# A change to a kernel

A Trainium2 kernel in raw Bass. Each change is traced through the code before it is run; then its result is given, and at the end why.

## The kernel

This version passes the check below.

~~~python
import concourse.bass as bass
from concourse import mybir
from contextlib import ExitStack
F32 = mybir.dt.float32
I32 = mybir.dt.int32
U32 = mybir.dt.uint32
ALU = mybir.AluOpType
ACT = mybir.ActivationFunctionType
def build_tower(nc, dense_ctx, ids, tables, W_top1, b_top1, W_top2, b_top2, W_top3, out):
    P = 128
    B, NF = ids.shape
    D = tables[0].shape[1]
    ND = dense_ctx.shape[1]
    NPAIR = NF * (NF - 1) // 2
    NZ, H1 = W_top1.shape
    H2 = W_top2.shape[1]
    assert D == P and B % P == 0 and NZ == NPAIR + ND and NF <= 32
    NT = B // P
    SLOTS = 2
    FP = 32
    SG = P // FP
    NG = P // SG
    TPB = 512 // P
    FGROUPS = [(f, min(TPB, NF - f)) for f in range(0, NF, TPB)]
    MGROUPS = [(m, min(TPB, NF - m)) for m in range(1, NF, TPB)]
    NFG, NMG = len(FGROUPS), len(MGROUPS)
    GPB = TPB
    NGB = NG // GPB
    KZ = [(k, min(P, NZ - k)) for k in range(0, NZ, P)]
    C1, C2 = H1 // P, H2 // P
    NB_ROWS = 2 * C2 + C1
    HC1 = C1 // 2
    assert HC1 == 2 and C2 == 2 and NT % SLOTS == 0 and NGB % 2 == 0
    with ExitStack() as ctx:
        def sb(name, shape, dt=F32):
            return ctx.enter_context(nc.sbuf_tensor(name, shape, dt))
        def psum(name, shape):
            return ctx.enter_context(nc.psum_tensor(name, shape, F32))
        def sem(name):
            return ctx.enter_context(nc.semaphore(name))
        idx = sb("idx", [P, NT, NF], I32)
        rows = sb("rows", [P, SLOTS, NF, D])
        cols = sb("cols", [P, SLOTS, P, FP])
        gram = sb("gram", [P, SLOTS, NF, NG])
        z = sb("z", [NG, SLOTS, SG, NZ])
        zT = sb("zT", [P, len(KZ), P])
        h1T = sb("h1T", [P, C1, P])
        h2T = sb("h2T", [P, C2, P])
        y = sb("y", [1, NT, NG, SG])
        w1 = sb("w1", [P, len(KZ), H1])
        w2 = sb("w2", [P, C1, H2])
        small_rows = sb("small_rows", [NB_ROWS, P])
        small = sb("small", [P, NB_ROWS])
        ident = sb("ident", [P, P])
        ps_cols = [psum(f"ps_cols{i}", [P, TPB, P]) for i in range(2)]
        ps_gram = [psum(f"ps_gram{i}", [P, GPB, P]) for i in range(2)]
        ps_pick = [psum(f"ps_pick{i}", [P, TPB, P]) for i in range(2)]
        ps_z = psum("ps_z", [P, 4, P])
        ps_h = psum("ps_h", [P, 4, P])
        bank_of = [ps_h, ps_z]
        ids_in = sem("ids_in")
        w1_in = sem("w1_in")
        w2_in = sem("w2_in")
        small_in = sem("small_in")
        dense_in = [sem(f"dense_in{s}") for s in range(SLOTS)]
        ident_zero = sem("ident_zero")
        ident_ready = sem("ident_ready")
        pad_ready = sem("pad_ready")
        rows_in = [[sem(f"rows_in{s}_{k}") for k in range(NFG)] for s in range(SLOTS)]
        small_turned = sem("small_turned")
        small_ready = sem("small_ready")
        rows_turned = sem("rows_turned")
        cols_ready = [sem("cols_ready_dve"), sem("cols_ready_act")]
        gram_made = sem("gram_made")
        gram_ready = [sem("gram_ready_dve"), sem("gram_ready_act")]
        gram_turned = sem("gram_turned")
        z_ready = [sem("z_ready_dve"), sem("z_ready_act")]
        z_turned = sem("z_turned")
        zT_ready = sem("zT_ready")
        h1_made = sem("h1_made")
        h1_ready = [sem("h1_ready_dve"), sem("h1_ready_act")]
        h2_made = sem("h2_made")
        h2_ready = [sem("h2_ready_dve"), sem("h2_ready_act")]
        y_made = sem("y_made")
        y_ready = sem("y_ready")
        out_done = sem("out_done")
        w3_col = C1 + C2
        block = ctx.enter_context(nc.Block())
        @block.sync
        def _(sp):
            sp.dma_start(idx[:], ids.rearrange("(t p) f -> p t f", p=P)).then_inc(ids_in, 16)
            sp.dma_start(small_rows[0:C1, :], b_top1.rearrange("(c p) -> c p", p=P)).then_inc(small_in, 16)
            sp.dma_start(small_rows[C1:C1 + C2, :], b_top2.rearrange("(c p) -> c p", p=P)).then_inc(small_in, 16)
            sp.dma_start(small_rows[w3_col:w3_col + C2, :],
                         W_top3.rearrange("(c p) one -> c (p one)", p=P)).then_inc(small_in, 16)
            nfull = NZ // P
            sp.dma_start(w1[:, 0:nfull, :],
                         W_top1[0:nfull * P, :].rearrange("(k p) o -> p k o", p=P)).then_inc(w1_in, 16)
            sp.dma_start(w1[0:NZ - nfull * P, nfull, :], W_top1[nfull * P:NZ, :]).then_inc(w1_in, 16)
            sp.dma_start(w2[:], W_top2.rearrange("(k p) o -> p k o", p=P)).then_inc(w2_in, 16)
            dense = dense_ctx.rearrange("(t g s) d -> t g s d", t=NT, s=SG)
            for t in range(NT):
                if t >= SLOTS:
                    sp.wait_ge(z_turned, t - SLOTS + 1)
                sp.dma_start(z[:, t % SLOTS, :, NPAIR:NZ], dense[t]).then_inc(dense_in[t % SLOTS], 16)
            sp.wait_ge(y_ready, NT)
            sp.dma_start(out.rearrange("b one -> one b"), y[:].rearrange("p t g s -> p (t g s)")).then_inc(out_done, 16)
            sp.wait_ge(out_done, 16)
        @block.gpsimd
        def _(pool):
            nc.gpsimd.memset(ident[:], 0.0).then_inc(ident_zero, 1)
            pool.wait_ge(ident_zero, 1)
            nc.gpsimd.affine_select(out=ident[:], in_=ident[:], compare_op=ALU.not_equal, fill=1.0, base=0,
                                    pattern=[[-1, P]], channel_multiplier=1).then_inc(ident_ready, 1)
            pool.wait_ge(ids_in, 16)
            for t in range(NT):
                for k, (f0, nf) in enumerate(FGROUPS):
                    if t >= SLOTS:
                        pool.wait_ge(rows_turned, NFG * (t - SLOTS) + k + 1)
                    for f in range(f0, f0 + nf):
                        nc.gpsimd.indirect_dma_start(
                            out=rows[:, t % SLOTS, f, :], out_offset=None, in_=tables[f],
                            in_offset=bass.IndirectOffsetOnAxis(ap=idx[:, t, f:f + 1].bitcast(U32), axis=0),
                        ).then_inc(rows_in[t % SLOTS][k], 16)
        @block.tensor
        def _(pe):
            pe.wait_ge(ident_ready, 1)
            pe.wait_ge(small_in, 48)
            nc.tensor.transpose(ps_z[:, 0, 0:NB_ROWS], small_rows[:, :],
                                ident[0:NB_ROWS, 0:NB_ROWS]).then_inc(small_turned, 1)
            pe.wait_ge(small_ready, 1)
            pe.wait_ge(pad_ready, 1)
            pe.wait_ge(w1_in, 32)
            pe.wait_ge(w2_in, 16)
            for pair in range(NT // SLOTS):
                for slot in range(SLOTS):
                    t = pair * SLOTS + slot
                    for k, (f0, nf) in enumerate(FGROUPS):
                        q = slot * NFG + k
                        pe.wait_ge(rows_in[slot][k], pair * (16 * nf) + 16 * nf)
                        pe.wait_ge(cols_ready[q % 2], pair * NFG + q // 2)
                        for j in range(nf):
                            last = nc.tensor.transpose(ps_cols[q % 2][:, j, :], rows[:, slot, f0 + j, :], ident[:])
                        last.then_inc(rows_turned, 1)
                    for e in range(2):
                        done = [q for q in range((slot + 1) * NFG) if q % 2 == e]
                        pe.wait_ge(cols_ready[e], pair * NFG + len(done))
                    for gb in range(NGB):
                        pe.wait_ge(gram_ready[gb % 2], t * (NGB // 2) + gb // 2)
                        for j in range(GPB):
                            s0 = (gb * GPB + j) * SG
                            group = cols[:, slot, s0:s0 + SG, :]
                            last = nc.tensor.matmul(
                                ps_gram[gb % 2][:, j, 0:SG * NF].rearrange("p (s m) -> p s m", s=SG),
                                group.rearrange("p s f -> p (s f)"), group[:, :, 0:NF], start=True, stop=True)
                        last.then_inc(gram_made, 1)
                    for e in range(2):
                        pe.wait_ge(gram_ready[e], t * (NGB // 2) + NGB // 2)
                    for k, (m0, nm) in enumerate(MGROUPS):
                        q = slot * NMG + k
                        pe.wait_ge(z_ready[q % 2], pair * NMG + q // 2)
                        for j in range(nm):
                            last = nc.tensor.transpose(ps_pick[q % 2][0:NG, j, :], gram[:, slot, m0 + j, :], ident[:])
                        last.then_inc(gram_turned, 1)
                    for e in range(2):
                        done = [q for q in range((slot + 1) * NMG) if q % 2 == e]
                        pe.wait_ge(z_ready[e], pair * NMG + len(done))
                    pe.wait_ge(dense_in[slot], pair * 16 + 16)
                    pe.wait_ge(y_ready, t)
                    for k, (k0, nk) in enumerate(KZ):
                        for s in range(SG):
                            last = nc.tensor.transpose(ps_z[0:nk, k, s * NG:(s + 1) * NG],
                                                       z[:, slot, s, k0:k0 + nk], ident[0:NG, 0:NG])
                    last.then_inc(z_turned, 1)
                    pe.wait_ge(zT_ready, t * 1 + 1)
                    for c in range(C1):
                        for k, (k0, nk) in enumerate(KZ):
                            last = nc.tensor.matmul(bank_of[c // HC1][:, c % HC1, :], w1[0:nk, k, c * P:(c + 1) * P], zT[0:nk, k, :],
                                                    start=(k == 0), stop=(k == len(KZ) - 1))
                        if c % HC1 == HC1 - 1:
                            last.then_inc(h1_made, 1)
                    for e in range(2):
                        pe.wait_ge(h1_ready[e], t + 1)
                    for c in range(C2):
                        for k in range(C1):
                            last = nc.tensor.matmul(bank_of[c][:, HC1, :], w2[:, k, c * P:(c + 1) * P], h1T[:, k, :],
                                                    start=(k == 0), stop=(k == C1 - 1))
                        last.then_inc(h2_made, 1)
                    for e in range(2):
                        pe.wait_ge(h2_ready[e], t + 1)
                    for k in range(C2):
                        last = nc.tensor.matmul(ps_z[0:1, 3, :], small[:, w3_col + k:w3_col + k + 1], h2T[:, k, :],
                                                start=(k == 0), stop=(k == C2 - 1))
                    last.then_inc(y_made, 1)
        def copies(eng, e, copy, relu, pair, slot):
            t = pair * SLOTS + slot
            for k, (f0, nf) in enumerate(FGROUPS):
                q = slot * NFG + k
                if q % 2 == e:
                    eng.wait_ge(rows_turned, pair * (SLOTS * NFG) + q + 1)
                    copy(cols[:, slot, :, f0:f0 + nf].rearrange("p b f -> p f b"),
                         ps_cols[e][:, 0:nf, :]).then_inc(cols_ready[e], 1)
            for gb in range(e, NGB, 2):
                eng.wait_ge(gram_made, t * NGB + gb + 1)
                for s in range(SG):
                    quad = slice(s * FP, (s + 1) * FP)
                    last = copy(gram[quad, slot, :, gb * GPB:(gb + 1) * GPB].rearrange("p m g -> p g m"),
                                ps_gram[e][quad, :, s * NF:(s + 1) * NF])
                last.then_inc(gram_ready[e], 1)
            for k, (m0, nm) in enumerate(MGROUPS):
                q = slot * NMG + k
                if q % 2 == e:
                    eng.wait_ge(gram_turned, pair * (SLOTS * NMG) + q + 1)
                    for j in range(nm):
                        m = m0 + j
                        last = copy(z[:, slot, :, m * (m - 1) // 2:m * (m + 1) // 2],
                                    ps_pick[e][0:NG, j, :].rearrange("p (s n) -> p s n", s=SG)[:, :, 0:m])
                    last.then_inc(z_ready[e], 1)
            if e == 0:
                eng.wait_ge(z_turned, t + 1)
                copy(zT[:, 0:NZ // P, :], ps_z[:, 0:NZ // P, :])
                copy(zT[0:NZ % P, NZ // P, :], ps_z[0:NZ % P, NZ // P, :]).then_inc(zT_ready, 1)
            eng.wait_ge(h1_made, t * 2 + e + 1)
            for j in range(HC1):
                c = e * HC1 + j
                last = relu(h1T[:, c, :], bank_of[e][:, j, :], small[:, c:c + 1])
            last.then_inc(h1_ready[e], 1)
            eng.wait_ge(h2_made, t * 2 + e + 1)
            relu(h2T[:, e, :], bank_of[e][:, HC1, :], small[:, C1 + e:C1 + e + 1]).then_inc(h2_ready[e], 1)
        @block.vector
        def _(dve):
            nc.vector.memset(cols[:, :, :, NF:FP], 0.0).then_inc(pad_ready, 1)
            dve.wait_ge(small_turned, 1)
            nc.vector.tensor_copy(small[:], ps_z[:, 0, 0:NB_ROWS]).then_inc(small_ready, 1)
            dve.wait_ge(small_ready, 1)
            def relu(o, i, bias):
                return nc.vector.tensor_scalar(o, i, bias, 0.0, ALU.add, ALU.max)
            with dve.Fori(0, NT // SLOTS) as pair:
                for slot in range(SLOTS):
                    copies(dve, 0, nc.vector.tensor_copy, relu, pair, slot)
        @block.scalar
        def _(act):
            act.wait_ge(small_ready, 1)
            def relu(o, i, bias):
                return nc.scalar.activation(o, i, ACT.Relu, bias=bias)
            with act.Fori(0, NT // SLOTS) as pair:
                for slot in range(SLOTS):
                    t = pair * SLOTS + slot
                    copies(act, 1, nc.scalar.copy, relu, pair, slot)
                    act.wait_ge(y_made, t + 1)
                    nc.scalar.copy(y[:, bass.ds(t, 1), :, :].rearrange("p t g s -> p (t s) g"),
                                   ps_z[0:1, 3, :].rearrange("p (s g) -> p s g", s=SG)).then_inc(y_ready, 1)
N_TABLES = 27
INPUTS = (["dense_ctx", "ids"] + [f"tbl_{i}" for i in range(N_TABLES)]
          + ["W_top1", "b_top1", "W_top2", "b_top2", "W_top3"])
def kernel(**inputs):
    import numpy as np
    import concourse.bacc as bacc
    from concourse.bass_utils import run_bass_kernel_spmd
    nc = bacc.Bacc("TRN2", target_bir_lowering=False, num_devices=1)
    arrays, args = {}, {}
    for name in INPUTS:
        a = np.ascontiguousarray(inputs[name])
        arrays[f"in_{name}"] = a
        args[name] = nc.dram_tensor(f"in_{name}", a.shape, mybir.dt.from_np(a.dtype), kind="ExternalInput").ap()
    out = nc.dram_tensor("out_y", (arrays["in_ids"].shape[0], 1), F32, kind="ExternalOutput").ap()
    build_tower(nc, args["dense_ctx"], args["ids"], [args[f"tbl_{i}"] for i in range(N_TABLES)],
                args["W_top1"], args["b_top1"], args["W_top2"], args["b_top2"], args["W_top3"], out)
    r = run_bass_kernel_spmd(nc, [arrays], core_ids=[0])
    return r.results[0]["out_y"]
~~~

## The check

Each version is built for the chip and then run in the instruction-level simulator with its race detector on. The run must end, and the outputs must be finite and agree with the reference within bounds. A version can fail by a data race, a semaphore race, a deadlock, NaN or inf, wrong values, a read of memory that it has not written, or a refusal by the build. The simulator fills memory that was never written with NaN and refuses most reads of bytes that still belong to an earlier tile. The race detector takes semaphore waits and drains, with what follows from them, as order. Queue order serves between TensorE's matmuls and transposes, except in the row-tile case below; on another engine it does not order a compute instruction's write after an earlier compute instruction's read, whatever the distance. It also counts as data races, when nothing orders them, two engines on one PSUM bank and 32-partition quadrant, reads included; two matmuls from different row tiles of one tiling mode into one bank and quadrant; and two Pool instructions in which different Q7 cores both read or both write the same 16 partitions, the cores being counted from each operand's start partition. A wait on an engine's compute instruction covers its earlier compute instructions. Most reads of SBUF or PSUM bytes last written under another tensor's name are refused, padding included.

## Change 1, to the kernel above

~~~diff
--- before.py
+++ after.py
@@ -6,6 +6,17 @@
 U32 = mybir.dt.uint32
 ALU = mybir.AluOpType
 ACT = mybir.ActivationFunctionType
+def arithmetic_runs(features, longest):
+    runs, i = [], 0
+    while i < len(features):
+        n, step = 1, 1
+        if i + 1 < len(features):
+            step = features[i + 1] - features[i]
+            while n < longest and i + n < len(features) and features[i + n] - features[i + n - 1] == step:
+                n += 1
+        runs.append((features[i], step, n))
+        i += n
+    return runs
 def build_tower(nc, dense_ctx, ids, tables, W_top1, b_top1, W_top2, b_top2, W_top3, out):
     P = 128
     B, NF = ids.shape
@@ -14,23 +25,84 @@
     NPAIR = NF * (NF - 1) // 2
     NZ, H1 = W_top1.shape
     H2 = W_top2.shape[1]
-    assert D == P and B % P == 0 and NZ == NPAIR + ND and NF <= 32
     NT = B // P
+    PAIR = 2
+    NPR = NT // PAIR
     SLOTS = 2
     FP = 32
     SG = P // FP
     NG = P // SG
     TPB = 512 // P
-    FGROUPS = [(f, min(TPB, NF - f)) for f in range(0, NF, TPB)]
-    MGROUPS = [(m, min(TPB, NF - m)) for m in range(1, NF, TPB)]
-    NFG, NMG = len(FGROUPS), len(MGROUPS)
-    GPB = TPB
-    NGB = NG // GPB
     KZ = [(k, min(P, NZ - k)) for k in range(0, NZ, P)]
+    LASTK = len(KZ) - 1
     C1, C2 = H1 // P, H2 // P
+    HC1 = C1 // 2
     NB_ROWS = 2 * C2 + C1
-    HC1 = C1 // 2
-    assert HC1 == 2 and C2 == 2 and NT % SLOTS == 0 and NGB % 2 == 0
+    w3_col = C1 + C2
+    assert D == P and B == NT * P and NT % PAIR == 0 and NZ == NPAIR + ND and NF <= FP
+    assert HC1 == 2 and C2 == 2
+    ONE_HOT = [13, 14, 15, 16, 22]
+    TP = 125
+    RPP = [tables[f].shape[0] // TP for f in ONE_HOT]
+    assert all(tables[f].shape[0] == TP * r for f, r in zip(ONE_HOT, RPP))
+    MAXR = max(RPP)
+    GATHERED = [f for f in range(NF) if f not in ONE_HOT]
+    LAST_PARTS = [(1, 16), (16, 24), (24, NF)]
+    PARTS = [[(1, NF)]] * (NT - 1) + [LAST_PARTS]
+    RUNS = [r for m0, m1 in [(0, 16), (16, 24), (24, NF)]
+            for r in arithmetic_runs([f for f in GATHERED if m0 <= f < m1], TPB)]
+    NR = len(RUNS)
+    def runs_below(m):
+        return sum(f0 < m for f0, _, _ in RUNS)
+    def groups_per_bank(part):
+        return min(512 // (SG * (part[1] - part[0])), NG // 2)
+    ORDER = []
+    def tile_stages(t, between):
+        made, stages = 0, []
+        for part in PARTS[t]:
+            need = runs_below(part[1])
+            while made < need:
+                stages.append(("turn", t, made))
+                made += 1
+            stages.append(("products", t, part))
+            stages.append(("pick", t, part))
+            if part[1] == NF and part[0] == 1:
+                stages += [("pairs", t, (0, LASTK + 1)), ("layer1", t, (0, LASTK + 1))]
+            elif part[1] == 24:
+                stages += [("pairs", t, (0, LASTK)), ("layer1", t, (0, LASTK))]
+            elif part[1] == NF:
+                stages += [("pairs", t, (LASTK, LASTK + 1)), ("layer1", t, (LASTK, LASTK + 1))]
+        stages.append(("rest", t, None))
+        for at, stage in sorted(between, key=lambda x: x[0], reverse=True):
+            stages.insert(at, stage)
+        return stages
+    def one_hots(pair, which):
+        return [("one_hot", pair, i) for i in which]
+    assert NPR == 2
+    ORDER += one_hots(0, [0, 1])
+    ORDER += tile_stages(0, [(1, s) for s in one_hots(0, [2])] + [(2, s) for s in one_hots(0, [3])]
+                         + [(3, s) for s in one_hots(0, [4])])
+    ORDER += tile_stages(1, [(0, s) for s in one_hots(1, [0])] + [(4, s) for s in one_hots(1, [1])])
+    ORDER += tile_stages(2, [(0, s) for s in one_hots(1, [2])] + [(2, s) for s in one_hots(1, [3])]
+                         + [(4, s) for s in one_hots(1, [4])])
+    ORDER += tile_stages(3, [])
+    turn_no = {(t, k): t * NR + k for t in range(NT) for k in range(NR)}
+    hot_no, work_no, work_end, pairs_no = {}, {}, {}, {}
+    n_work = 0
+    for stage in ORDER:
+        kind, t, what = stage
+        if kind == "one_hot":
+            hot_no[t, what] = len(hot_no)
+        if kind in ("products", "pick"):
+            uses = (NG // groups_per_bank(what) if kind == "products"
+                    else -(-(what[1] - what[0]) // TPB))
+            work_no[stage] = n_work
+            n_work += uses
+            work_end[stage] = n_work
+        if kind == "pairs":
+            pairs_no[stage] = len(pairs_no)
+    def uses_of(e, n):
+        return (n + 1 - e) // 2
     with ExitStack() as ctx:
         def sb(name, shape, dt=F32):
             return ctx.enter_context(nc.sbuf_tensor(name, shape, dt))
@@ -40,8 +112,8 @@
             return ctx.enter_context(nc.semaphore(name))
         idx = sb("idx", [P, NT, NF], I32)
         rows = sb("rows", [P, SLOTS, NF, D])
-        cols = sb("cols", [P, SLOTS, P, FP])
-        gram = sb("gram", [P, SLOTS, NF, NG])
+        cols = sb("cols", [P, NT, P, FP])
+        gram = sb("gram", [P, NF, NG])
         z = sb("z", [NG, SLOTS, SG, NZ])
         zT = sb("zT", [P, len(KZ), P])
         h1T = sb("h1T", [P, C1, P])
@@ -52,29 +124,40 @@
         small_rows = sb("small_rows", [NB_ROWS, P])
         small = sb("small", [P, NB_ROWS])
         ident = sb("ident", [P, P])
+        table = [sb(f"table{i}", [TP, RPP[i], D]) for i in range(len(ONE_HOT))]
+        row_no_int = sb("row_no_int", [P, 2, MAXR], I32)
+        row_no = {r: sb(f"row_no{r}", [P, r]) for r in sorted(set(RPP))}
+        wide_ids = sb("wide_ids", [P, 2, PAIR, P])
+        one_hot = sb("one_hot", [TP, 2, MAXR, PAIR * P])
         ps_cols = [psum(f"ps_cols{i}", [P, TPB, P]) for i in range(2)]
-        ps_gram = [psum(f"ps_gram{i}", [P, GPB, P]) for i in range(2)]
-        ps_pick = [psum(f"ps_pick{i}", [P, TPB, P]) for i in range(2)]
-        ps_z = psum("ps_z", [P, 4, P])
-        ps_h = psum("ps_h", [P, 4, P])
-        bank_of = [ps_h, ps_z]
+        ps_work = [psum(f"ps_work{i}", [P, 512]) for i in range(2)]
+        ps_z = psum("ps_z", [P, TPB, P])
+        ps_ids = psum("ps_ids", [P, PAIR, P])
+        ps_tower = [psum("ps_tower0", [P, TPB, P]), psum("ps_tower1", [P, TPB, P])]
+        ps_hot = ps_tower[1]
         ids_in = sem("ids_in")
         w1_in = sem("w1_in")
         w2_in = sem("w2_in")
         small_in = sem("small_in")
+        table_in = [sem(f"table_in{i}") for i in range(len(ONE_HOT))]
         dense_in = [sem(f"dense_in{s}") for s in range(SLOTS)]
         ident_zero = sem("ident_zero")
         ident_ready = sem("ident_ready")
+        row_no_made = sem("row_no_made")
+        row_no_ready = sem("row_no_ready")
         pad_ready = sem("pad_ready")
-        rows_in = [[sem(f"rows_in{s}_{k}") for k in range(NFG)] for s in range(SLOTS)]
+        rows_in = [[sem(f"rows_in{s}_{k}") for k in range(NR)] for s in range(SLOTS)]
         small_turned = sem("small_turned")
         small_ready = sem("small_ready")
+        wide_ready = sem("wide_ready")
+        ids_turned = sem("ids_turned")
+        hot_ready = sem("hot_ready")
+        hot_made = sem("hot_made")
+        hot_cols = sem("hot_cols")
         rows_turned = sem("rows_turned")
         cols_ready = [sem("cols_ready_dve"), sem("cols_ready_act")]
-        gram_made = sem("gram_made")
-        gram_ready = [sem("gram_ready_dve"), sem("gram_ready_act")]
-        gram_turned = sem("gram_turned")
-        z_ready = [sem("z_ready_dve"), sem("z_ready_act")]
+        work_made = sem("work_made")
+        work_out = [sem("work_out_dve"), sem("work_out_act")]
         z_turned = sem("z_turned")
         zT_ready = sem("zT_ready")
         h1_made = sem("h1_made")
@@ -84,15 +167,24 @@
         y_made = sem("y_made")
         y_ready = sem("y_ready")
         out_done = sem("out_done")
-        w3_col = C1 + C2
+        hot_base = [sum(RPP[:i]) for i in range(len(RPP))]
+        def hots_before(pair, i):
+            return sum(RPP[j] for (q, j), n in hot_no.items() if n < hot_no[pair, i])
         block = ctx.enter_context(nc.Block())
         @block.sync
         def _(sp):
             sp.dma_start(idx[:], ids.rearrange("(t p) f -> p t f", p=P)).then_inc(ids_in, 16)
-            sp.dma_start(small_rows[0:C1, :], b_top1.rearrange("(c p) -> c p", p=P)).then_inc(small_in, 16)
-            sp.dma_start(small_rows[C1:C1 + C2, :], b_top2.rearrange("(c p) -> c p", p=P)).then_inc(small_in, 16)
-            sp.dma_start(small_rows[w3_col:w3_col + C2, :],
-                         W_top3.rearrange("(c p) one -> c (p one)", p=P)).then_inc(small_in, 16)
+            wide = TP // 16 * 16
+            for i, f in enumerate(ONE_HOT):
+                whole = tables[f].rearrange("(p r) d -> p r d", p=TP)
+                sp.dma_start(table[i][0:wide], whole[0:wide]).then_inc(table_in[i], 16)
+                sp.dma_start(table[i][wide:TP], whole[wide:TP]).then_inc(table_in[i], 16)
+                if i == 0:
+                    sp.dma_start(small_rows[0:C1, :], b_top1.rearrange("(c p) -> c p", p=P)).then_inc(small_in, 16)
+                    sp.dma_start(small_rows[C1:C1 + C2, :],
+                                 b_top2.rearrange("(c p) -> c p", p=P)).then_inc(small_in, 16)
+                    sp.dma_start(small_rows[w3_col:w3_col + C2, :],
+                                 W_top3.rearrange("(c p) one -> c (p one)", p=P)).then_inc(small_in, 16)
             nfull = NZ // P
             sp.dma_start(w1[:, 0:nfull, :],
                          W_top1[0:nfull * P, :].rearrange("(k p) o -> p k o", p=P)).then_inc(w1_in, 16)
@@ -104,152 +196,257 @@
                     sp.wait_ge(z_turned, t - SLOTS + 1)
                 sp.dma_start(z[:, t % SLOTS, :, NPAIR:NZ], dense[t]).then_inc(dense_in[t % SLOTS], 16)
             sp.wait_ge(y_ready, NT)
-            sp.dma_start(out.rearrange("b one -> one b"), y[:].rearrange("p t g s -> p (t g s)")).then_inc(out_done, 16)
+            sp.dma_start(out.rearrange("b one -> one b"),
+                         y[:].rearrange("p t g s -> p (t g s)")).then_inc(out_done, 16)
             sp.wait_ge(out_done, 16)
         @block.gpsimd
         def _(pool):
             nc.gpsimd.memset(ident[:], 0.0).then_inc(ident_zero, 1)
+            for n, r in enumerate(row_no):
+                nc.gpsimd.iota(row_no_int[:, n, 0:r], pattern=[[1, r]], base=0,
+                               channel_multiplier=r).then_inc(row_no_made, 1)
             pool.wait_ge(ident_zero, 1)
             nc.gpsimd.affine_select(out=ident[:], in_=ident[:], compare_op=ALU.not_equal, fill=1.0, base=0,
                                     pattern=[[-1, P]], channel_multiplier=1).then_inc(ident_ready, 1)
             pool.wait_ge(ids_in, 16)
             for t in range(NT):
-                for k, (f0, nf) in enumerate(FGROUPS):
+                for k, (f0, step, n) in enumerate(RUNS):
                     if t >= SLOTS:
-                        pool.wait_ge(rows_turned, NFG * (t - SLOTS) + k + 1)
-                    for f in range(f0, f0 + nf):
+                        pool.wait_ge(rows_turned, turn_no[t - SLOTS, k] + 1)
+                    for f in range(f0, f0 + step * n, step):
                         nc.gpsimd.indirect_dma_start(
                             out=rows[:, t % SLOTS, f, :], out_offset=None, in_=tables[f],
                             in_offset=bass.IndirectOffsetOnAxis(ap=idx[:, t, f:f + 1].bitcast(U32), axis=0),
                         ).then_inc(rows_in[t % SLOTS][k], 16)
         @block.tensor
         def _(pe):
+            def spread_ids(pair, i):
+                n = hot_no[pair, i]
+                pe.wait_ge(wide_ready, n + 1)
+                if n:
+                    before = [q for q, m in hot_no.items() if m == n - 1][0]
+                    pe.wait_ge(hot_ready, hots_before(*before) + RPP[before[1]])
+                for b in range(PAIR):
+                    last = nc.tensor.transpose(ps_ids[:, b, :], wide_ids[:, n % 2, b, :], ident[:])
+                last.then_inc(ids_turned, 1)
+            def one_hot_products(pair, i):
+                n = hot_no[pair, i]
+                if n == 0:
+                    spread_ids(pair, i)
+                if pair == 0:
+                    pe.wait_ge(table_in[i], 32)
+                if n:
+                    pe.wait_ge(hot_cols, n)
+                tiles_done = sum(s[0] == "rest" for s in ORDER[:ORDER.index(("one_hot", pair, i))])
+                if tiles_done:
+                    pe.wait_ge(h2_ready[1], tiles_done)
+                for j in range(RPP[i]):
+                    if j == RPP[i] - 2 and n + 1 < len(hot_no):
+                        spread_ids(*[q for q, m in hot_no.items() if m == n + 1][0])
+                    pe.wait_ge(hot_ready, hots_before(pair, i) + j + 1)
+                    last = nc.tensor.matmul(ps_hot[:, 0:PAIR, :].rearrange("p b s -> p (b s)"),
+                                            table[i][:, j, :], one_hot[:, n % 2, j, :],
+                                            start=(j == 0), stop=(j == RPP[i] - 1))
+                last.then_inc(hot_made, 1)
+            def turn(t, k):
+                f0, step, n = RUNS[k]
+                u = turn_no[t, k]
+                pe.wait_ge(rows_in[t % SLOTS][k], 16 * n * (t // SLOTS + 1))
+                if u >= 2:
+                    pe.wait_ge(cols_ready[u % 2], u // 2)
+                for j in range(n):
+                    last = nc.tensor.transpose(ps_cols[u % 2][:, j, :], rows[:, t % SLOTS, f0 + step * j, :], ident[:])
+                last.then_inc(rows_turned, 1)
+            def products(t, part):
+                m0, m1 = part
+                for e in range(2):
+                    pe.wait_ge(cols_ready[e], uses_of(e, turn_no[t, runs_below(m1) - 1] + 1))
+                pe.wait_ge(hot_cols, max(n for (pair, _), n in hot_no.items() if pair == t // PAIR) + 1)
+                per = groups_per_bank(part)
+                for gb in range(NG // per):
+                    u = work_no["products", t, part] + gb
+                    if u >= 2:
+                        pe.wait_ge(work_out[u % 2], u // 2)
+                    for j in range(per):
+                        s0 = (gb * per + j) * SG
+                        group = cols[:, t, s0:s0 + SG, :]
+                        width = SG * (m1 - m0)
+                        last = nc.tensor.matmul(
+                            ps_work[u % 2][:, j * width:(j + 1) * width].rearrange("p (s m) -> p s m", s=SG),
+                            group.rearrange("p s f -> p (s f)"), group[:, :, m0:m1], start=True, stop=True)
+                    last.then_inc(work_made, 1)
+            def pick(t, part):
+                m0, m1 = part
+                for e in range(2):
+                    pe.wait_ge(work_out[e], uses_of(e, work_end["products", t, part]))
+                for b, m in enumerate(range(m0, m1, TPB)):
+                    u = work_no["pick", t, part] + b
+                    if b >= 2:
+                        pe.wait_ge(work_out[u % 2], u // 2)
+                    for j in range(min(TPB, m1 - m)):
+                        last = nc.tensor.transpose(ps_work[u % 2][0:NG, j * P:(j + 1) * P], gram[:, m + j, :], ident[:])
+                    last.then_inc(work_made, 1)
+            def pairs(t, chunks):
+                last_part = [p for p in PARTS[t] if chunks[1] > LASTK or p[1] <= 24][-1]
+                for e in range(2):
+                    pe.wait_ge(work_out[e], uses_of(e, work_end["pick", t, last_part]))
+                if chunks[1] > LASTK:
+                    pe.wait_ge(dense_in[t % SLOTS], 16 * (t // SLOTS + 1))
+                n = pairs_no["pairs", t, chunks]
+                if n:
+                    pe.wait_ge(zT_ready, n)
+                for k in range(*chunks):
+                    k0, nk = KZ[k]
+                    for s in range(SG):
+                        last = nc.tensor.transpose(ps_z[0:nk, k, s * NG:(s + 1) * NG],
+                                                   z[:, t % SLOTS, s, k0:k0 + nk], ident[0:NG, 0:NG])
+                last.then_inc(z_turned, 1)
+            def layer1(t, chunks):
+                pe.wait_ge(zT_ready, pairs_no["pairs", t, chunks] + 1)
+                if t == 0 and chunks[0] == 0:
+                    pe.wait_ge(w1_in, 32)
+                if chunks[0] == 0:
+                    if t:
+                        pe.wait_ge(y_ready, t)
+                    hots = sum(s[0] == "one_hot" for s in ORDER[:ORDER.index(("layer1", t, chunks))])
+                    pe.wait_ge(hot_cols, hots)
+                for c in range(C1):
+                    for k in range(*chunks):
+                        nk = KZ[k][1]
+                        last = nc.tensor.matmul(ps_tower[c // HC1][:, c % HC1, :], w1[0:nk, k, c * P:(c + 1) * P],
+                                                zT[0:nk, k, :], start=(k == 0 and c % HC1 == 0),
+                                                stop=(k == LASTK), skip_group_check=True)
+                    if chunks[1] > LASTK and c % HC1 == HC1 - 1:
+                        last.then_inc(h1_made, 1)
+            def rest_of_tower(t):
+                if t == 0:
+                    pe.wait_ge(w2_in, 16)
+                for e in range(2):
+                    pe.wait_ge(h1_ready[e], t + 1)
+                for c in range(C2):
+                    for k in range(C1):
+                        last = nc.tensor.matmul(ps_tower[c][:, HC1, :], w2[:, k, c * P:(c + 1) * P], h1T[:, k, :],
+                                                start=(k == 0), stop=(k == C1 - 1))
+                    last.then_inc(h2_made, 1)
+                for k in range(C2):
+                    pe.wait_ge(h2_ready[k], t + 1)
+                    if k == 0:
+                        pe.wait_ge(h2_ready[1], t + 1)
+                    last = nc.tensor.matmul(ps_tower[0][0:1, HC1 + 1, :], small[:, w3_col + k:w3_col + k + 1],
+                                            h2T[:, k, :], start=(k == 0), stop=(k == C2 - 1))
+                last.then_inc(y_made, 1)
             pe.wait_ge(ident_ready, 1)
             pe.wait_ge(small_in, 48)
             nc.tensor.transpose(ps_z[:, 0, 0:NB_ROWS], small_rows[:, :],
                                 ident[0:NB_ROWS, 0:NB_ROWS]).then_inc(small_turned, 1)
             pe.wait_ge(small_ready, 1)
             pe.wait_ge(pad_ready, 1)
-            pe.wait_ge(w1_in, 32)
-            pe.wait_ge(w2_in, 16)
-            for pair in range(NT // SLOTS):
-                for slot in range(SLOTS):
-                    t = pair * SLOTS + slot
-                    for k, (f0, nf) in enumerate(FGROUPS):
-                        q = slot * NFG + k
-                        pe.wait_ge(rows_in[slot][k], pair * (16 * nf) + 16 * nf)
-                        pe.wait_ge(cols_ready[q % 2], pair * NFG + q // 2)
-                        for j in range(nf):
-                            last = nc.tensor.transpose(ps_cols[q % 2][:, j, :], rows[:, slot, f0 + j, :], ident[:])
-                        last.then_inc(rows_turned, 1)
-                    for e in range(2):
-                        done = [q for q in range((slot + 1) * NFG) if q % 2 == e]
-                        pe.wait_ge(cols_ready[e], pair * NFG + len(done))
-                    for gb in range(NGB):
-                        pe.wait_ge(gram_ready[gb % 2], t * (NGB // 2) + gb // 2)
-                        for j in range(GPB):
-                            s0 = (gb * GPB + j) * SG
-                            group = cols[:, slot, s0:s0 + SG, :]
-                            last = nc.tensor.matmul(
-                                ps_gram[gb % 2][:, j, 0:SG * NF].rearrange("p (s m) -> p s m", s=SG),
-                                group.rearrange("p s f -> p (s f)"), group[:, :, 0:NF], start=True, stop=True)
-                        last.then_inc(gram_made, 1)
-                    for e in range(2):
-                        pe.wait_ge(gram_ready[e], t * (NGB // 2) + NGB // 2)
-                    for k, (m0, nm) in enumerate(MGROUPS):
-                        q = slot * NMG + k
-                        pe.wait_ge(z_ready[q % 2], pair * NMG + q // 2)
-                        for j in range(nm):
-                            last = nc.tensor.transpose(ps_pick[q % 2][0:NG, j, :], gram[:, slot, m0 + j, :], ident[:])
-                        last.then_inc(gram_turned, 1)
-                    for e in range(2):
-                        done = [q for q in range((slot + 1) * NMG) if q % 2 == e]
-                        pe.wait_ge(z_ready[e], pair * NMG + len(done))
-                    pe.wait_ge(dense_in[slot], pair * 16 + 16)
-                    pe.wait_ge(y_ready, t)
-                    for k, (k0, nk) in enumerate(KZ):
+            do = {"one_hot": one_hot_products, "turn": turn, "products": products, "pick": pick,
+                  "pairs": pairs, "layer1": layer1}
+            for kind, t, what in ORDER:
+                if kind == "rest":
+                    rest_of_tower(t)
+                else:
+                    do[kind](t, what)
+        def copies(eng, e, copy, relu, kind, t, what):
+            if kind == "turn":
+                f0, step, n = RUNS[what]
+                u = turn_no[t, what]
+                if u % 2 == e:
+                    eng.wait_ge(rows_turned, u + 1)
+                    copy(cols[:, t, :, f0:f0 + step * (n - 1) + 1:step].rearrange("p b f -> p f b"),
+                         ps_cols[e][:, 0:n, :]).then_inc(cols_ready[e], 1)
+            if kind == "products":
+                m0, m1 = what
+                per, width = groups_per_bank(what), m1 - m0
+                for gb in range(NG // per):
+                    u = work_no[kind, t, what] + gb
+                    if u % 2 == e:
+                        eng.wait_ge(work_made, u + 1)
+                        made = ps_work[e][:, 0:per * SG * width].rearrange("p (g s m) -> p g s m", s=SG, m=width)
                         for s in range(SG):
-                            last = nc.tensor.transpose(ps_z[0:nk, k, s * NG:(s + 1) * NG],
-                                                       z[:, slot, s, k0:k0 + nk], ident[0:NG, 0:NG])
-                    last.then_inc(z_turned, 1)
-                    pe.wait_ge(zT_ready, t * 1 + 1)
-                    for c in range(C1):
-                        for k, (k0, nk) in enumerate(KZ):
-                            last = nc.tensor.matmul(bank_of[c // HC1][:, c % HC1, :], w1[0:nk, k, c * P:(c + 1) * P], zT[0:nk, k, :],
-                                                    start=(k == 0), stop=(k == len(KZ) - 1))
-                        if c % HC1 == HC1 - 1:
-                            last.then_inc(h1_made, 1)
-                    for e in range(2):
-                        pe.wait_ge(h1_ready[e], t + 1)
-                    for c in range(C2):
-                        for k in range(C1):
-                            last = nc.tensor.matmul(bank_of[c][:, HC1, :], w2[:, k, c * P:(c + 1) * P], h1T[:, k, :],
-                                                    start=(k == 0), stop=(k == C1 - 1))
-                        last.then_inc(h2_made, 1)
-                    for e in range(2):
-                        pe.wait_ge(h2_ready[e], t + 1)
-                    for k in range(C2):
-                        last = nc.tensor.matmul(ps_z[0:1, 3, :], small[:, w3_col + k:w3_col + k + 1], h2T[:, k, :],
-                                                start=(k == 0), stop=(k == C2 - 1))
-                    last.then_inc(y_made, 1)
-        def copies(eng, e, copy, relu, pair, slot):
-            t = pair * SLOTS + slot
-            for k, (f0, nf) in enumerate(FGROUPS):
-                q = slot * NFG + k
-                if q % 2 == e:
-                    eng.wait_ge(rows_turned, pair * (SLOTS * NFG) + q + 1)
-                    copy(cols[:, slot, :, f0:f0 + nf].rearrange("p b f -> p f b"),
-                         ps_cols[e][:, 0:nf, :]).then_inc(cols_ready[e], 1)
-            for gb in range(e, NGB, 2):
-                eng.wait_ge(gram_made, t * NGB + gb + 1)
-                for s in range(SG):
-                    quad = slice(s * FP, (s + 1) * FP)
-                    last = copy(gram[quad, slot, :, gb * GPB:(gb + 1) * GPB].rearrange("p m g -> p g m"),
-                                ps_gram[e][quad, :, s * NF:(s + 1) * NF])
-                last.then_inc(gram_ready[e], 1)
-            for k, (m0, nm) in enumerate(MGROUPS):
-                q = slot * NMG + k
-                if q % 2 == e:
-                    eng.wait_ge(gram_turned, pair * (SLOTS * NMG) + q + 1)
-                    for j in range(nm):
-                        m = m0 + j
-                        last = copy(z[:, slot, :, m * (m - 1) // 2:m * (m + 1) // 2],
-                                    ps_pick[e][0:NG, j, :].rearrange("p (s n) -> p s n", s=SG)[:, :, 0:m])
-                    last.then_inc(z_ready[e], 1)
-            if e == 0:
-                eng.wait_ge(z_turned, t + 1)
-                copy(zT[:, 0:NZ // P, :], ps_z[:, 0:NZ // P, :])
-                copy(zT[0:NZ % P, NZ // P, :], ps_z[0:NZ % P, NZ // P, :]).then_inc(zT_ready, 1)
-            eng.wait_ge(h1_made, t * 2 + e + 1)
-            for j in range(HC1):
-                c = e * HC1 + j
-                last = relu(h1T[:, c, :], bank_of[e][:, j, :], small[:, c:c + 1])
-            last.then_inc(h1_ready[e], 1)
-            eng.wait_ge(h2_made, t * 2 + e + 1)
-            relu(h2T[:, e, :], bank_of[e][:, HC1, :], small[:, C1 + e:C1 + e + 1]).then_inc(h2_ready[e], 1)
+                            quad = slice(s * FP, (s + 1) * FP)
+                            last = copy(gram[quad, m0:m1, gb * per:(gb + 1) * per].rearrange("p m g -> p g m"),
+                                        made[quad, :, s, :])
+                        last.then_inc(work_out[e], 1)
+            if kind == "pick":
+                m0, m1 = what
+                for b, mb in enumerate(range(m0, m1, TPB)):
+                    u = work_no[kind, t, what] + b
+                    if u % 2 == e:
+                        eng.wait_ge(work_made, u + 1)
+                        for m in range(mb, min(mb + TPB, m1)):
+                            picked = ps_work[e][0:NG, (m - mb) * P:(m - mb + 1) * P]
+                            last = copy(z[:, t % SLOTS, :, m * (m - 1) // 2:m * (m + 1) // 2],
+                                        picked.rearrange("p (s n) -> p s n", s=SG)[:, :, 0:m])
+                        last.then_inc(work_out[e], 1)
+            if kind == "pairs" and e == 0:
+                eng.wait_ge(z_turned, pairs_no[kind, t, what] + 1)
+                if what[0] < LASTK:
+                    last = copy(zT[:, what[0]:LASTK, :], ps_z[:, what[0]:LASTK, :])
+                if what[1] > LASTK:
+                    nk = KZ[LASTK][1]
+                    last = copy(zT[0:nk, LASTK, :], ps_z[0:nk, LASTK, :])
+                last.then_inc(zT_ready, 1)
+            if kind == "rest":
+                eng.wait_ge(h1_made, t * 2 + e + 1)
+                for j in range(HC1):
+                    c = e * HC1 + j
+                    last = relu(h1T[:, c, :], ps_tower[e][:, j, :], small[:, c:c + 1])
+                last.then_inc(h1_ready[e], 1)
+                eng.wait_ge(h2_made, t * 2 + e + 1)
+                relu(h2T[:, e, :], ps_tower[e][:, HC1, :], small[:, C1 + e:C1 + e + 1]).then_inc(h2_ready[e], 1)
         @block.vector
         def _(dve):
+            def relu(o, i, bias):
+                return nc.vector.tensor_scalar(o, i, bias, 0.0, ALU.add, ALU.max)
             nc.vector.memset(cols[:, :, :, NF:FP], 0.0).then_inc(pad_ready, 1)
+            dve.wait_ge(row_no_made, len(row_no))
+            for n, r in enumerate(row_no):
+                nc.vector.tensor_copy(row_no[r][:], row_no_int[:, n, 0:r]).then_inc(row_no_ready, 1)
             dve.wait_ge(small_turned, 1)
             nc.vector.tensor_copy(small[:], ps_z[:, 0, 0:NB_ROWS]).then_inc(small_ready, 1)
             dve.wait_ge(small_ready, 1)
-            def relu(o, i, bias):
-                return nc.vector.tensor_scalar(o, i, bias, 0.0, ALU.add, ALU.max)
-            with dve.Fori(0, NT // SLOTS) as pair:
-                for slot in range(SLOTS):
-                    copies(dve, 0, nc.vector.tensor_copy, relu, pair, slot)
+            dve.wait_ge(row_no_ready, len(row_no))
+            for kind, t, what in ORDER:
+                if kind == "one_hot":
+                    n = hot_no[t, what]
+                    dve.wait_ge(ids_turned, n + 1)
+                    if n >= 2:
+                        dve.wait_ge(hot_made, n - 1)
+                    for j in range(RPP[what]):
+                        nc.vector.tensor_scalar(one_hot[:, n % 2, j, :], ps_ids[0:TP, :, :].rearrange("p b s -> p (b s)"),
+                                                row_no[RPP[what]][0:TP, j:j + 1], None,
+                                                ALU.is_equal).then_inc(hot_ready, 1)
+                copies(dve, 0, nc.vector.tensor_copy, relu, kind, t, what)
         @block.scalar
         def _(act):
-            act.wait_ge(small_ready, 1)
             def relu(o, i, bias):
                 return nc.scalar.activation(o, i, ACT.Relu, bias=bias)
-            with act.Fori(0, NT // SLOTS) as pair:
-                for slot in range(SLOTS):
-                    t = pair * SLOTS + slot
-                    copies(act, 1, nc.scalar.copy, relu, pair, slot)
+            def widen(n):
+                pair, i = [q for q, m in hot_no.items() if m == n][0]
+                if n >= 2:
+                    act.wait_ge(ids_turned, n - 1)
+                f = ONE_HOT[i]
+                one = idx[:, pair * PAIR:(pair + 1) * PAIR, f:f + 1]
+                nc.scalar.copy(wide_ids[:, n % 2, :, :], one.to_broadcast([P, PAIR, P])).then_inc(wide_ready, 1)
+            act.wait_ge(ids_in, 16)
+            widen(0)
+            widen(1)
+            act.wait_ge(small_ready, 1)
+            for kind, t, what in ORDER:
+                copies(act, 1, nc.scalar.copy, relu, kind, t, what)
+                if kind == "one_hot":
+                    n = hot_no[t, what]
+                    act.wait_ge(hot_made, n + 1)
+                    nc.scalar.copy(cols[:, t * PAIR:(t + 1) * PAIR, :, ONE_HOT[what]],
+                                   ps_hot[:, 0:PAIR, :]).then_inc(hot_cols, 1)
+                    if n + 2 < len(hot_no):
+                        widen(n + 2)
+                if kind == "rest":
                     act.wait_ge(y_made, t + 1)
-                    nc.scalar.copy(y[:, bass.ds(t, 1), :, :].rearrange("p t g s -> p (t s) g"),
-                                   ps_z[0:1, 3, :].rearrange("p (s g) -> p s g", s=SG)).then_inc(y_ready, 1)
+                    nc.scalar.copy(y[:, t, :, :].rearrange("p g s -> p s g"),
+                                   ps_tower[0][0:1, HC1 + 1, :].rearrange("p (s g) -> p s g", s=SG)).then_inc(y_ready, 1)
 N_TABLES = 27
 INPUTS = (["dense_ctx", "ids"] + [f"tbl_{i}" for i in range(N_TABLES)]
           + ["W_top1", "b_top1", "W_top2", "b_top2", "W_top3"])
~~~

### Trace

1. Hunks in order.
- `arithmetic_runs` groups features; new constants, `ONE_HOT`, `PARTS`, `RUNS` and `ORDER` make a static stage list, and counters (`turn_no`, `hot_no`, `work_no`, `work_end`, `pairs_no`) number its uses.
- SBUF: `cols` grows to `NT` tile slots, `gram` loses its slot, and `table`, `row_no_int`, `row_no`, `wide_ids` and `one_hot` are new.
- PSUM: `ps_work` ×2, `ps_ids` and `ps_tower` ×2 replace `ps_gram`, `ps_pick` and `ps_h`. `ps_hot` aliases `ps_tower[1]`.
- Semaphores: table, row number, wide, ids, hot and work ones are added.
- SP loads the tables in two pieces each. Pool adds iotas and gathers only the runs.
- TensorE becomes stage functions; the last tile is split into parts (1,16), (16,24), (24,27).
- DVE makes one-hots. ACT widens ids and copies the looked-up columns. Both run unrolled.

2. Runs. `GATHERED` below 16 is 0..12, giving 0-3, 4-7, 8-11 and 12. From 16 to 24 it is 17-20 and then 21, 23 with step 2. The rest is 24-26. So NR = 7, `runs_below(16)` = 4, `runs_below(24)` = 6 and `runs_below(27)` = 7. The slice for 21, 23 is `21:24:2`, two columns, and matches `range(21, 25, 2)`.

3. Turn counters. For u = 2, `pe.wait_ge(cols_ready[0], 1)` covers the copy of u = 0. For u = 27, the last, it is `cols_ready[1]` ≥ 13, the uses 1..25. Pool at t = 2, k = 0 waits `rows_turned` ≥ 1 and at t = 3, k = 6 waits ≥ 14, both matching `turn_no`. These close.

4. Lookup chain. Iota gives p·r + j, and the table view `(p r) d` holds that row at partition p, index j. `wide_ids` transposed puts the id on every partition, so `is_equal` with `row_no` picks the right row. Does `spread_ids` overwrite `ps_ids` while DVE reads? It waits `hot_ready` at `hots_before(*before) + RPP`, all comparisons of the previous feature. `one_hot` reuse at n = 2 waits `hot_made` ≥ 1. `widen(2)` waits `ids_turned` ≥ 1. These close.

5. Hot products in the tower bank. `ps_hot` shares `ps_tower[1]`. Each feature waits `hot_cols` ≥ n, then `h2_ready[1]` ≥ tiles done, so ACT has read the bank. Layer 1 waits `hot_cols` ≥ the hots before it. All pair 0 hots precede the products of tile 0 (insertions at 1, 2, 3, before the seven turns end), and pair 1's precede those of tile 2. The wait for 5 or 10 can be met.

6. Work banks. Part (1,27) has width 104, per = 4, 8 uses, then 7 pick uses. Parts of tile 3: width 60, per 8, 4 uses; width 32, per 16, 2 uses; width 12, per 16, 2 uses. All fit 512 columns. `pick` first waits all product copies by `uses_of`, and from b = 2 waits u // 2. Single `gram`: the next product copy waits `work_made` of a matmul issued after the earlier picks; the Trainium skill on the tensor engine says matmuls complete in program order, so the old reads are over.

7. Layer 1 flags. `start=(k == 0 and c % HC1 == 0)` clears the bank at c = 0; at c = 1, k = 0 the bits are clear, so the write overwrites. The Trainium skill's PSUM page allows exactly this for disjoint columns. In tile 3 the second chunk adds without a start, and no start falls on these banks in between. The first chunk ends at 128·LASTK; with LASTK = 2, 256 columns fit inside the 24·23/2 = 276 pair columns ready. ND is not printed, so LASTK is taken as 2.

8. PSUM space. Seven whole banks plus `ps_ids` at 1 KiB per partition fit 16 KiB. Whether the following `ps_tower0` starts on a bank boundary depends on the allocator, which is not printed. It stays a possibility without weight. The table sizes are not printed either, so no SBUF total can be formed.

9. New moved read: the products of tile 3. Stage order is turns (3, 0..3), then `("products", 3, (1, 16))`. The waits cover `runs_below(16)` = 4 runs and the hot columns. At this point `cols[:, 3, :, f]` holds f = 0..12 from the runs, f = 13..16 and 22 from the lookups, and f = 27..31 from the memset.
The moving operand is `group[:, :, 1:16]`, all written. The stationary operand is `group.rearrange("p s f -> p (s f)")`, all 32 features of 4 samples. Who has written f = 17..21 and 23..26 in slot 3?

10. The candidates are the DVE memset, `memset(cols[:, :, :, NF:FP], 0.0)`, which reaches 27..31 only; the ACT copy, `ONE_HOT` features only; and the turn copies, which write slot t only. Those for (3, 4), (3, 5) and (3, 6) wait `rows_turned` ≥ 26, 27 and 28, raised by transposes issued after these products. `cols` now has NT = 4 slots, so no earlier tile left finite numbers in slot 3. The nine columns are never written before this read, on every schedule, and hold the NaN fill. Tiles 0 to 2 have one part, with all seven runs below 27, and are free of this.

11. Following the NaN. The stationary column s·32 + 17 is NaN, so output row s·32 + 17 of `ps_work` is NaN for all columns. The copy takes `quad` whole, 32 rows, so `gram[s*32+17, 1:16, g]` becomes NaN. `pick` transposes `gram[:, m, :]` over all 128 partitions against `ident`. If computed as a product, NaN times 0 spoils every output of that column; if moved as data, the NaN stays at n ≥ 17 and `[:, :, 0:m]` with m ≤ 15 drops it. Either way NaN has appeared in PSUM and `gram` on the way. Part (16,24) repeats it with f = 24..26.

12. Correction to a possible reading of step 10 as a race: the later turn copies are ordered after the product reads by `rows_turned`, so there is no unordered pair, only missing data.

13. Remaining places. `zT` is rewritten after `z_turned`, which follows the earlier layer 1 on TensorE. SP refills dense for t = 3 after `z_turned` ≥ 2, tile 1's. The y copy reads `ps_tower[0]` after `y_made`, and the next layer 1 waits `y_ready`. These close.

14. Weighing. Semaphores and bank reuse hold as traced. The certain fault is the stationary read of unwritten feature columns in the last tile's first part, which brings NaN into the products. The same event could be reported as a read of unwritten memory, but the fill shows it as NaN. The forecast is failure by NaN on the way; the possible offset of `ps_tower0` ranks far below.

Verdict before the run: it produces NaN or inf (chance of passing: 13 in 100).

### Result

The version read memory that it had not written, or went out of bounds.

~~~text
RuntimeError: Attempt to read data for sbuf tensor cols (id: 8) accessed memory that's partially uninitialized
~~~

## Trying a fix

Steps 9 and 10 found it: the refused tensor `cols` (id 8) is read by the products of tile 3, part (1, 16), whose stationary operand takes all 32 features while 17..21 and 23..26 are unwritten. A repair can give those columns finite bytes before that read.

~~~diff
--- before.py
+++ after.py
@@ -401,5 +401,5 @@
             def relu(o, i, bias):
                 return nc.vector.tensor_scalar(o, i, bias, 0.0, ALU.add, ALU.max)
-            nc.vector.memset(cols[:, :, :, NF:FP], 0.0).then_inc(pad_ready, 1)
+            nc.vector.memset(cols[:, :, :, LAST_PARTS[0][1]:FP], 0.0).then_inc(pad_ready, 1)
             dve.wait_ge(row_no_made, len(row_no))
             for n, r in enumerate(row_no):
~~~

The memset now reaches features 16..31 in every slot, which also covers 24..26 in part (16, 24). TensorE waits for `pad_ready` before the transposes and lookups whose semaphores release every later writer of `cols`, so no write is left unordered. Zero rows land at n of 16 or more, which the pick drops. No count or space changes. The start bank of `ps_tower0` after the half-bank `ps_ids`, and the unprinted ND, could hide a second fault. Chance of passing: 79 in 100.

The patched version passed the check.

The pass confirms that tile 3's early products were the fault and that neither `ps_tower0` nor the unprinted ND hid another in this check; the patched version was not run on a chip. The patch cures it and keeps the three parts. It gives up a narrow fill: slots 0..2 are zeroed from feature 16 too, though all their features below 27 are written before any product.

## Why change 1 failed

The check decides the case: a matmul's read of SBUF bytes that have not been written is refused, whether or not the result is used later. Before the change, TensorE waited for every `cols_ready` copy of a tile before its first product, so both operands were complete.

On a chip, finite leftovers in those columns would be discarded, since `[:, :, 0:m]` keeps no feature that is not yet turned. Whether a leftover NaN or inf would pass through the transposes of `gram` into kept values is left open; not run.

The trace in hindsight. The cause was found, but the reported kind of failure was missed. Steps 9 and 10 decided it. Step 14 is false at "the fill shows it as NaN": the simulator refused the read itself. Step 11 is false at "Either way NaN has appeared in PSUM and `gram` on the way": the run stopped at the read, so no such product is shown. Step 7 took LASTK as 2 from an unprinted ND, and step 8 left the place of `ps_tower0` open. The patched version keeps both unchanged, so they do not fail this check.

To carry over. When a product is split so that it starts before all columns are ready, check the full extent of both operands, not only the sliced one, for a writer before the first read. A matmul's read of never-written SBUF bytes is refused at that read, before its NaN can travel.
